# Cross-attention, soft slot routing and a sixteen-expert gated feed-forward layer

A Trainium2 kernel in raw Bass, and a series of changes to it. Each change is traced through the code, then its result is given.

The attention phase runs a software pipeline over 16 batches in which SP, Pool, DVE, ACT and PE each execute the same steps `t`, and step `t` works on keys of batch `b + 3`, values of `b + 2`, maxima of `b + 1` and weights of `b`. Keys and queries are split into three bf16 parts and loaded by SP into one of three `kq` buffers, whose rows from partition 96 up hold ones, the mask parts and the negated maxima. Beside the pipeline the slot embeddings are normalised, scaled and shifted in `slot`, then transposed by PE and copied by ACT into `seT`, which the routing phase multiplies with the normalised tokens. Routing forms the combine and dispatch softmaxes, and the expert phase applies a Gelu-gated feed-forward pass for each expert pair. Within a phase, order between engines comes from explicit semaphores, most of them awaited at counts that grow with the batch index.

## The inputs

The reference program's inputs, by name, type and shape:

~~~text
x: float32 [16, 100, 256]
ctx_1024: float32 [16, 361, 256]
mask_Bx1x1xS2_ff1: float32 [16, 1, 1, 361]
L0_xattn_wq: float32 [256, 256]
L0_xattn_bq: float32 [256]
L0_xattn_wk: float32 [256, 256]
L0_xattn_bk: float32 [256]
L0_xattn_wv: float32 [256, 256]
L0_xattn_bv: float32 [256]
L0_xattn_wo: float32 [256, 256]
L0_xattn_bo: float32 [256]
L0_ffn_norm_g: float32 [256]
L0_ffn_norm_b: float32 [256]
L0_ffn_slot_g: float32 [256]
L0_ffn_slot_b: float32 [256]
L0_ffn_scale: float32 [1]
L0_ffn_slot_embeds: float32 [16, 64, 256]
L0_ffn_Wg: float32 [16, 256, 512]
L0_ffn_bg: float32 [16, 512]
L0_ffn_Wu: float32 [16, 256, 512]
L0_ffn_bu: float32 [16, 512]
L0_ffn_Wd: float32 [16, 512, 256]
L0_ffn_bd: float32 [16, 256]
~~~

## The kernel

This version passes the check below. Parts that the changes do not touch are left out, as marked.

~~~python
from contextlib import ExitStack
import concourse.bass as bass
from concourse import mybir
ALU = mybir.AluOpType
ACT = mybir.ActivationFunctionType
AX = mybir.AxisListType
F32 = mybir.dt.float32
F32R = mybir.dt.float32r
BF16 = mybir.dt.bfloat16
F16 = mybir.dt.float16
P = 128
BANK = 512
B, N, S, D = 16, 100, 361, 256
H = 16
HD = D // H
SCALE_INV = HD ** 0.5
MASK_ADD = 1e9
LN_EPS = 1e-5
E, SL, F = 16, 64, 512
PRODUCTS = [(0, 0), (1, 0), (0, 1), (1, 1), (2, 0), (0, 2)]
KQ_LOADS = 2 * len(PRODUCTS) + 1
ROWS_A = HD * len(PRODUCTS) + 3
ROWS_B = ROWS_A + 2
KC, NKC = 121, 3
KLAST = S - KC * (NKC - 1)
HH = H // 2
HB = HH // 2
NHALF = 2 * NKC
NB = 2 * NHALF
NG = H // 2
NBUF = 3
SLOTS = 14
AT = {
# ... lines 34 to 40 left out
OW = 3 * HD + 1
V_GROUPS = [(0, 2), (2, 3)]
def kc_size(j):
    return KC if j < NKC - 1 else KLAST
def at(ap, b):
    v = ap[bass.ds(b, 1)]
    names = " ".join("abcd"[:len(v.shape) - 1])
    return v.rearrange(f"o {names} -> (o {names.split()[0]}) {' '.join(names.split()[1:])}")
def at_mid(t, b):
    return t[:, bass.ds(b, 1), :].rearrange("p o d -> p (o d)")
# ... lines 51 to 56 left out
SC = E * SL // P
SG = SC // 2
BH = B // 2
ROWS = BH * SL
FC = F // P
# ... lines 62 to 65 left out
SLOTS_RT = 6
AT_RT = {
# ... lines 68 to 72 left out
def attention_phase(nc, ctx, a, keep):
# ... lines 74 to 76 left out
    def sb(name, shape, dt):
        return ctx.enter_context(nc.sbuf_tensor(name, shape, dt))
    def sem(name):
        return ctx.enter_context(nc.semaphore(name))
    def banks(name):
        return [ctx.enter_context(nc.psum_tensor(f"{name}{i}", [P, BANK], F32)) for i in range(2)]
# ... lines 83 to 120 left out
    kq_dram = [nc.dram_tensor(f"kq_parts{i}", [D, 3, S + N], BF16, kind="Internal").ap() for i in range(NBUF)]
    mask_dram = nc.dram_tensor("mask_parts", [B, 3, S], BF16, kind="Internal").ap()
# ... lines 123 to 139 left out
    def steps(eng, step):
        for t in range(-3, 3):
            step(t, t, 0)
        trips = (B - 7) // NBUF
        with eng.Fori(0, trips) as trip:
            for i in range(NBUF):
                step(NBUF * trip + 3 + i, 3 + i, trip)
        for t in range(NBUF * trips + 3, B + 2):
            step(t, t, 0)
# ... lines 149 to 167 left out
    def _(sp):
# ... lines 169 to 181 left out
        sp.wait_ge(mask_stored, 16)
        def step(b, t, trip):
            out, weights, maxima, values, keys = stages(t)
            if maxima:
                m, i = b + 1, (t + 1) % NBUF
                sp.wait_ge(max_hi, m + 1)
                sp.wait_ge(max_lo, m + 1)
                for r in range(2):
                    sp.dma_start(kq[i][ROWS_A + r:ROWS_A + r + 1, :, S:S + N], max_p[:, r, :]).then_inc(maxrow_in, 16)
                if t + 4 < B:
                    sp.wait_ge(v_done, 2 * m + 2)
                    sp.sem_inc(waited, 1)
                    load_ctx(b + 4, (t + 4) % NBUF)
            if keys:
                p, i = b + 3, (t + 3) % NBUF
                if weights:
                    sp.wait_ge(st_done, NB * (b + 1))
                if t < 0:
                    if p < 2:
                        sp.wait_ge(rows_set, p + 1)
                    else:
                        sp.wait_ge(rows_set_pool, 1)
                sp.dma_start(kq[i][3 * 32:ROWS_A, :, 0:S],
                             at(mask_dram, p).rearrange("r (o k) -> r o k", o=1).broadcast_to([3, H, S])
                             ).then_inc(kq_in[i], 16)
                sp.wait_ge(kq_hi, p + 1)
                sp.wait_ge(kq_mid, p + 1)
                sp.wait_ge(kq_lo, p + 1)
                sp.dma_start(kq_dram[i].rearrange("(c p) r k -> p c r k", p=P), kq_p[:]).then_inc(parts_stored, 16)
                sp.wait_ge(parts_stored, 16 * p + 16)
                by_head = kq_dram[i].rearrange("(h d) r k -> d h r k", d=HD)
                for n, (kp, qp) in enumerate(PRODUCTS):
                    rows = slice(HD * n, HD * n + HD)
                    sp.dma_start(kq[i][rows, :, 0:S], by_head[:, :, kp, 0:S]).then_inc(kq_in[i], 16)
                    sp.dma_start(kq[i][rows, :, S:S + N], by_head[:, :, qp, S:S + N]).then_inc(kq_in[i], 16)
        steps(sp, step)
    @block.gpsimd
    def _(pool):
        def residual(lo, hi):
            nc.gpsimd.tensor_tensor(x1_all[:, lo:hi], x_all[:, lo:hi], bo[:].rearrange("p (o d) -> p o d", o=1).broadcast_to([N, hi - lo, D]),
                                    ALU.add).then_inc(base_ready, 1)
        def step(b, t, trip):
            out, weights, maxima, values, keys = stages(t)
            p, n, m = b + 3, b + 2, b + 1
            if keys:
# ... lines 227 to 229 left out
                pool.sem_inc(waited, 1)
                nc.gpsimd.tensor_scalar(var_eps[:], mv[:, 1:2], LN_EPS, None, ALU.add).then_inc(ln_var, 1)
                pool.wait_ge(ln_var, p + 1)
                nc.gpsimd.tensor_tensor(rstd[:], var_eps[:], neg_half[0:N, :], ALU.pow).then_inc(ln_rstd, 1)
            if weights:
                low_part(nc.gpsimd, pool, b, t, pool_halves[0], p_lo_pool)
            if values:
                for g, (j0, j1) in enumerate(V_GROUPS):
                    kn = KC if j1 < NKC else KLAST
                    pool.wait_ge(v_res, 2 * n + g + 1)
                    pool.wait_ge(v_mid, 2 * n + g + 1)
                    nc.gpsimd.tensor_tensor(v_part(v3[(t + 2) % NBUF], 2, j0, j1, kn), v_heads(v_r, j0, j1, kn),
                                            v_part(v3[(t + 2) % NBUF], 1, j0, j1, kn), ALU.subtract).then_inc(v_lo, 1)
            if weights:
                for i in pool_halves[1:]:
                    low_part(nc.gpsimd, pool, b, t, i, p_lo_pool)
            if keys:
                pool.wait_ge(kq_res, p + 1)
                pool.wait_ge(kq_mid, p + 1)
                if t >= -2:
                    pool.wait_ge(parts_stored, 16 * p)
                nc.gpsimd.tensor_tensor(kq_p[:, :, 2, :], kq_r[:], kq_p[:, :, 1, :], ALU.subtract).then_inc(kq_lo, 1)
            if t == -2:
                pool.wait_ge(slot_means, SC)
                nc.gpsimd.tensor_scalar(slot_ve[:], slot_mv[:, :, 1], LN_EPS, None, ALU.add).then_inc(slot_var, 1)
                pool.wait_ge(slot_var, 1)
                nc.gpsimd.tensor_tensor(slot_rs[:], slot_ve[:], neg_half[:].broadcast_to([P, SC]), ALU.pow).then_inc(slot_rstd, 1)
                pool.wait_ge(slot_rstd, 1)
                pool.memset(kq[2][3 * 32:ROWS_B, :, :], 1.0).then_inc(rows_set_pool, 1)
                pool.wait_ge(rows_set_pool, 1)
                pool.wait_ge(vec_in, 32)
                pool.wait_ge(x_in[0], 16)
                residual(0, 4)
            if t in (-1, 0, 1):
                pool.wait_ge(x_in[1], 16)
                residual(4 * t + 8, 4 * t + 12)
            gain, bias = (v[:].rearrange("p (o d) -> p o d", o=1).broadcast_to([P, SC, D]) for v in (slot_g, slot_b))
            if t == B - 3:
                pool.wait_ge(slot_norm, SC)
                pool.wait_ge(slot_gain, 2)
                nc.gpsimd.tensor_tensor(slot[:], slot[:], gain, ALU.mult).then_inc(slot_scaled, 1)
            if t == B - 2:
                pool.wait_ge(slot_scaled, 1)
                nc.gpsimd.tensor_tensor(slot[:], slot[:], bias, ALU.add).then_inc(slot_ready, 1)
        steps(pool, step)
    @block.vector
    def _(dve):
        for i in range(NBUF):
            dve.memset(v3[i][:, :, :, 3 * HD:OW], 1.0).then_inc(ones_set, 1)
        dve.wait_ge(mask_ld, 16)
        nc.vector.tensor_scalar(mask_f[:], mask_in[:], -1.0, MASK_ADD * SCALE_INV, ALU.add, ALU.mult).then_inc(mask_step, 1)
        dve.wait_ge(mask_step, 1)
        nc.vector.tensor_copy(mask_p[:, 0, :], mask_f[:]).then_inc(mask_step, 1)
        dve.wait_ge(mask_step, 2)
        nc.vector.tensor_tensor(mask_r[:], mask_f[:], mask_p[:, 0, :], ALU.subtract).then_inc(mask_step, 1)
        dve.wait_ge(mask_step, 3)
        nc.vector.tensor_copy(mask_p[:, 1, :], mask_r[:]).then_inc(mask_step, 1)
        dve.wait_ge(mask_step, 4)
        nc.vector.tensor_tensor(mask_p[:, 2, :], mask_r[:], mask_p[:, 1, :], ALU.subtract).then_inc(mask_done, 1)
        def slot_embeddings():
            dve.wait_ge(slot_in, 16 * 6)
            nc.vector.tensor_scalar(slot_g[:], slot_g[:], scale[:], None, ALU.mult).then_inc(slot_gain, 1)
            nc.vector.tensor_scalar(slot_b[:], slot_b[:], scale[:], None, ALU.mult).then_inc(slot_gain, 1)
            for j in range(SC):
                nc.vector.bn_stats(slot_st[:, j, :], slot[:, j, :]).then_inc(slot_stats, 1)
            for j in range(SC):
                dve.wait_ge(slot_stats, j + 1)
                nc.vector.bn_aggr(slot_mv[:, j, :], slot_st[:, j, :]).then_inc(slot_means, 1)
            dve.wait_ge(slot_means, SC)
            dve.wait_ge(slot_rstd, 1)
            for j in range(SC):
                nc.vector.tensor_scalar(slot[:, j, :], slot[:, j, :], slot_mv[:, j, 0:1], slot_rs[:, j:j + 1], ALU.subtract, ALU.mult).then_inc(slot_norm, 1)
        def part(s, b, t, trip):
            out, weights, maxima, values, keys = stages(t)
            p, n, m = b + 3, b + 2, b + 1
            def head_maxima(h):
                dve.wait_ge(s_done, H * m + h + 1)
                if h == 0 and t >= 0:
                    dve.wait_ge(maxT_done, m)
                nc.vector.tensor_reduce(head_max[:, h:h + 1], rows_ps[h % 2][0:N, 0:S], AX.X, ALU.max).then_inc(max_ready, 1)
            def value_rest(g):
                j0, j1 = V_GROUPS[g]
# ... lines 312 to 318 left out
                if maxima and s == AT["max"] + h // AT["heads"]:
                    head_maxima(h)
            for i in dve_halves:
                if weights and s == AT["low"] + 2 * i:
                    low_part(nc.vector, dve, b, t, i, p_lo_dve)
            if s == AT["ln"] and keys:
                dve.wait_ge(x_in[0 if t < 1 else 1], 16)
                if t >= -2:
                    dve.wait_ge(ln_rstd, p)
                nc.vector.bn_stats(stats[:], at_mid(x_all, p)).then_inc(ln_stats, 1)
                dve.wait_ge(ln_stats, p + 1)
                dve.sem_inc(waited, 1)
                nc.vector.bn_aggr(mv[:], stats[:]).then_inc(ln_mv, 1)
            if s == AT["xl"] and keys:
                dve.wait_ge(ln_rstd, p + 1)
                if t >= -2:
                    dve.wait_ge(xlT_done, p)
                nc.vector.tensor_scalar(xl[:], at_mid(x_all, p), mv[:, 0:1], rstd[:], ALU.subtract, ALU.mult).then_inc(xl_ready, 1)
                if t < -1:
                    dve.memset(kq[p][3 * 32:ROWS_B, :, :], 1.0).then_inc(rows_set, 1)
            if s == AT["sum"] and out:
                dve.wait_ge(pv_done, NHALF * b)
                if t >= 2:
                    dve.wait_ge(attn_ready, b - 1)
                for g in range(2):
                    hs = slice(HH * g, HH * g + HH)
                    nc.vector.tensor_reduce(o_sum[:, hs, :], o_ps[g][:, :, 0:3 * HD].rearrange("p h (r d) -> p h d r", r=3),
                                            AX.X, ALU.add).then_inc(osum_ready, 1)
                    nc.vector.reciprocal(r_den[:, hs], o_ps[g][:, :, 3 * HD]).then_inc(rden_ready, 1)
            if s == AT["att_n"] and out:
                dve.wait_ge(osum_ready, 2 * b)
                dve.wait_ge(rden_ready, 2 * b)
                if t >= 2:
                    dve.wait_ge(att_ready, b - 1)
                nc.vector.tensor_tensor(att_n[:], o_sum[:], r_den[:].rearrange("p (h o) -> p h o", o=1).broadcast_to([N, H, HD]),
                                        ALU.mult).then_inc(attn_ready, 1)
            if s == AT["att"] and out:
                dve.wait_ge(attn_ready, b)
                dve.wait_ge(vec_in, 32)
                if t >= 2:
                    dve.wait_ge(attT_done, b - 1)
                nc.vector.tensor_tensor(att[:], att_n[:].rearrange("p h d -> p (h d)"), bv[:], ALU.add).then_inc(att_ready, 1)
            if s == AT["kq_res"] and keys:
                dve.wait_ge(kq_hi, p + 1)
                if t >= -2:
                    dve.wait_ge(kq_lo, p)
                nc.vector.tensor_tensor(kq_r[:], kq_f[:], kq_p[:, :, 0, :], ALU.subtract).then_inc(kq_res, 1)
            if s == AT["x1"] and out:
                dve.wait_ge(y_done, b)
                dve.wait_ge(base_ready, 1 if t == 1 else 4)
                nc.vector.tensor_tensor(at_mid(x1_all, b - 1), y_ps, at_mid(x1_all, b - 1), ALU.add).then_inc(x1_ready, 1)
            if s == AT["max_parts"] and maxima:
                dve.wait_ge(maxT_done, m + 1)
                if t >= 0:
                    dve.wait_ge(maxrow_in, 32 * m)
                nc.vector.tensor_scalar(max_p[:, 0, :], maxT_ps, -1.0, None, ALU.mult).then_inc(max_hi, 1)
                dve.wait_ge(max_hi, m + 1)
                nc.vector.scalar_tensor_tensor(max_p[:, 1, :], maxT_ps, -1.0, max_p[:, 0, :], ALU.mult, ALU.subtract).then_inc(max_lo, 1)
            for g in range(2):
                if s == AT["v_res"][g] and values:
# ... lines 379 to 387 left out
    def _(act):
# ... lines 389 to 395 left out
        act.dma_start(bo[:], a["bo"].partition_broadcast(N)).then_inc(vec_in, 16)
        act.dma_start(slot[:], a["slot_embeds"].rearrange("(j two) s d -> (two s) j d", two=2)).then_inc(slot_in, 16)
        for t, n, rows in ((slot_g, "slot_g", P), (slot_b, "slot_b", P), (scale, "scale", P), (keep["norm_g"], "norm_g", N), (keep["norm_b"], "norm_b", N)):
            act.dma_start(t[:], a[n].partition_broadcast(rows)).then_inc(slot_in, 16)
        act.wait_ge(bias_in, 32)
        def part(s, b, t, trip):
            out, weights, maxima, values, keys = stages(t)
            p, n, m = b + 3, b + 2, b + 1
            def keys_out(c):
                act.wait_ge(k_done, 2 * p + c + 1)
                if t >= -2:
                    act.wait_ge(kq_res, p)
                nc.scalar.activation(kq_f[:, c, 0:S], k_ps[c], ACT.Identity, bias=bk[:, c:c + 1]).then_inc(k_f_ready, 1)
            def value_hi(g):
                j0, j1 = V_GROUPS[g]
# ... lines 411 to 431 left out
            if keys:
# ... lines 433 to 440 left out
                if s == AT["q_out"]:
                    act.wait_ge(q_done, p + 1)
                    for c in range(2):
                        nc.scalar.activation(kq_f[:, c, S:S + N], q_ps[:, c, :], ACT.Identity, bias=bq[:, c:c + 1]).then_inc(q_f_ready, 1)
                if s == AT["kq_hi"]:
                    act.wait_ge(k_f_ready, 2 * p + 2)
# ... lines 447 to 450 left out
                if s == AT["kq_mid"]:
                    act.wait_ge(kq_res, p + 1)
                    nc.scalar.activation(kq_p[:, :, 1, :], kq_r[:], ACT.Copy).then_inc(kq_mid, 1)
            if out and s == AT["attT_out"]:
                act.wait_ge(attT_done, b)
                if t >= 2:
                    act.wait_ge(y_done, b - 1)
                nc.scalar.activation(attT[:], attT_ps, ACT.Copy).then_inc(attT_ready, 1)
            if values:
                for g in range(2):
                    if s == AT["v_hi"][g]:
                        value_hi(g)
                    if s == AT["v_mid"][g]:
                        value_mid(g)
        def step(b, t, trip):
            for s in range(SLOTS):
                part(s + SLOTS, b - 1, t - 1, trip)
                part(s, b, t, trip)
            if t == B - 1:
                for g in range(SC // 2):
                    act.wait_ge(seT_done, g + 1)
                    nc.scalar.activation(seT[:, :, 2 * g * P:(2 * g + 2) * P], rows_ps[g % 2][:, :].rearrange("p (c s) -> p c s", c=2),
                                         ACT.Copy).then_inc(seT_ready, 1)
        steps(act, step)
    @block.tensor
    def _(pe):
        pe.wait_ge(keep["ident_set"], 2)
        pe.wait_ge(ones_set, NBUF)
        def part(s, b, t, trip):
            out, weights, maxima, values, keys = stages(t)
            p, n, m = b + 3, b + 2, b + 1
            def scores(h):
                if h == 0:
                    turn = trip + (t + 1) // NBUF
                    pe.wait_ge(kq_in[(t + 1) % NBUF], 16 * KQ_LOADS * (turn + 1))
                    if t >= 0:
                        pe.wait_ge(max_lo, m)
                if h >= 2 or t >= 0:
                    pe.wait_ge(max_ready, H * m + h - 1)
                k = kq[(t + 1) % NBUF]
                nc.tensor.matmul(rows_ps[h % 2][0:N, 0:S], k[0:ROWS_A, h, S:S + N], k[0:ROWS_A, h, 0:S],
                                 start=True, stop=True).then_inc(s_done, 1)
            def scores_t(u):
# ... lines 494 to 499 left out
                for e in range(HB):
                    h = (u % 4) * HB + e
                    mm = nc.tensor.matmul(cols_ps[u % 2][0:kn, e * N:e * N + N], kq[t % NBUF][0:ROWS_B, h, j * KC:j * KC + kn],
                                          kq[t % NBUF][0:ROWS_B, h, S:S + N], start=True, stop=True)
                mm.then_inc(st_done, 1)
# ... lines 505 to 575 left out
            if out:
                if s == AT["attT"]:
# ... lines 578 to 583 left out
                    for c in range(2):
                        mm = nc.tensor.transpose(attT_ps[:, c, :], att[:, c * P:(c + 1) * P], ident[0:N, 0:N])
                    mm.then_inc(attT_done, 1)
                if s == AT["y"]:
                    if t == 1:
                        pe.wait_ge(w_in["o"], 16)
                    pe.wait_ge(attT_ready, b)
                    for kc in range(2):
                        mm = nc.tensor.matmul(y_ps, attT[:, kc, :], w["o"][:, kc, :], start=(kc == 0), stop=(kc == 1))
                    mm.then_inc(y_done, 1)
            for j in range(NKC):
                if values and s == AT["v"][j]:
                    values_proj(j)
            if maxima:
                if s == AT["maxT"]:
                    pe.wait_ge(max_ready, H * (m + 1))
                    nc.tensor.transpose(maxT_ps, head_max[:], ident[0:N, 0:N]).then_inc(maxT_done, 1)
            if weights and s - AT["pv"] in range(0, 2 * NHALF, 2):
                weighted((s - AT["pv"]) // 2)
        def step(b, t, trip):
            for s in range(SLOTS):
                part(s + SLOTS, b - 1, t - 1, trip)
                part(s, b, t, trip)
            if t == B - 1:
                pe.wait_ge(slot_ready, 1)
                pe.wait_ge(max_lo, B)
                for g in range(SC // 2):
                    if g >= 2:
                        pe.wait_ge(seT_ready, g - 1)
                    for c in range(2):
                        for j in range(2):
                            mm = nc.tensor.transpose(rows_ps[g % 2][:, (2 * c + j) * P:(2 * c + j + 1) * P], slot[:, 2 * g + j, c * P:(c + 1) * P], ident[:])
                    mm.then_inc(seT_done, 1)
        steps(pe, step)
def routing_phase(nc, ctx, a, keep):
    x1_all, xn_all, ident, neg_half, seT = keep["x1"], keep["xn"], keep["ident"], keep["neg_half"], keep["seT"]
    norm_g, norm_b = keep["norm_g"], keep["norm_b"]
    combine_dram, dispatch_dram = keep["combine_dram"], keep["dispatch_dram"]
    def sb(name, shape, dt):
        return ctx.enter_context(nc.sbuf_tensor(name, shape, dt))
    def sem(name):
        return ctx.enter_context(nc.semaphore(name))
    def psum(name, shape):
        return ctx.enter_context(nc.psum_tensor(name, shape, F32))
    bank_x = psum("rt_x", [P, BANK])
    logits = psum("rt_logits", [P, 2, BANK])
    lT_ps = psum("rt_lT", [P, 2, BANK])
    out_ps = psum("rt_out", [P, 2, BANK])
    xnT_ps = bank_x[:, 0:2 * N].rearrange("p (c n) -> p c n", c=2)
    st, mv, ve, rs = sb("rt_st", [N, 6], F32), sb("rt_mv", [N, 2], F32), sb("rt_ve", [N, 1], F32), sb("rt_rs", [N, 1], F32)
    st2, mv2, ve2, rs2 = sb("rt_st2", [N, 6], F32), sb("rt_mv2", [N, 2], F32), sb("rt_ve2", [N, 1], F32), sb("rt_rs2", [N, 1], F32)
    y1, y2, y3, xn = (sb(f"rt_{n}", [N, D], F32) for n in ("y1", "y2", "y3", "xn"))
    xnT = sb("rt_xnT", [P, 2, N], F32)
    neg_max, z_tok, e_comb = sb("neg_max", [N, 1], F32), sb("z_tok", [N, 1], F32), sb("e_comb", [N, E * SL], F32)
    l_sb = sb("l_sb", [N, E * SL], F32)
    neg_max_s, z_slot, rz_slot = sb("neg_max_s", [P, SC], F32), sb("z_slot", [P, SC], F32), sb("rz_slot", [P, SC], F32)
    e_disp, disp_n = sb("e_disp", [P, SC, N], F32), sb("disp_n", [P, SC, N], F32)
    combT, dispT = keep["combT"], keep["dispT"]
    l1_stats, l1_mv, l1_ve, l1_rs, l1_ready = (sem("l1_" + n) for n in ("stats", "mv", "ve", "rs", "ready"))
# ... lines 643 to 649 left out
    def steps(eng, step):
        for t in range(-2, 3):
            step(t, t)
        with eng.Fori(3, B - 2) as b:
            step(b, 3)
        for t in range(B - 2, B + 2):
            step(t, t)
# ... lines 657 to 661 left out
    def _(sp):
        def step(b, t):
            weights, exps, logit, norm = stages(t)
            if t == B - 2:
                sp.wait_ge(disp_stored, 16 * (B - 3))
                sp.dma_start(keep["disp"][:, 0:BH], dispatch_dram[0, :, 0:BH]).then_inc(keep["disp_first"][0], 16)
            if weights:
                sp.wait_ge(combT_ready, 2 * b)
                sp.dma_start(combine_dram[:, :, bass.ds(b - 1, 1), :].rearrange("j p o n -> p j (o n)"), combT[:]).then_inc(comb_stored, 16)
                sp.wait_ge(dispT_ready, 2 * b)
                sp.dma_start(dispatch_dram[:, :, bass.ds(b - 1, 1), :].rearrange("j n o s -> n j (o s)"),
                             dispT[:].rearrange("n (j s) -> n j s", j=SC)).then_inc(disp_stored, 16)
        steps(sp, step)
    @block.gpsimd
    def _(pool):
        def step(b, t):
            weights, exps, logit, norm = stages(t)
            p = b + 2
            if weights:
                pool.wait_ge(edisp_ready, SC * b)
                pool.wait_ge(rzs_ready, b)
                if t >= 2:
                    pool.wait_ge(dispT_done, 2 * (b - 1))
                nc.gpsimd.tensor_tensor(disp_n[:], e_disp[:], rz_slot[:].rearrange("p (j o) -> p j o", o=1).broadcast_to([P, SC, N]),
                                        ALU.mult).then_inc(dispn_ready, 1)
            if norm:
                pool.wait_ge(l1_mv, p + 1)
                pool.sem_inc(waited, 1)
                nc.gpsimd.tensor_scalar(ve[:], mv[:, 1:2], LN_EPS, None, ALU.add).then_inc(l1_ve, 1)
                pool.wait_ge(l1_ve, p + 1)
                if t >= -1:
                    pool.wait_ge(l1_ready, p)
                nc.gpsimd.tensor_tensor(rs[:], ve[:], neg_half[0:N, :], ALU.pow).then_inc(l1_rs, 1)
                pool.wait_ge(l2_mv, p + 1)
                pool.sem_inc(waited, 1)
                nc.gpsimd.tensor_scalar(ve2[:], mv2[:, 1:2], LN_EPS, None, ALU.add).then_inc(l2_ve, 1)
                pool.wait_ge(l2_ve, p + 1)
                if t >= -1:
                    pool.wait_ge(l2_n, p)
                nc.gpsimd.tensor_tensor(rs2[:], ve2[:], neg_half[0:N, :], ALU.pow).then_inc(l2_rs, 1)
            if t in (-1, 0):
                load_gate_up(pool, a, keep, t + 1, 0)
            if t == 1:
                load_hidden_bias(pool, a, keep)
                for e in range(2):
                    load_down(pool, a, keep, e, 0)
        steps(pool, step)
    @block.vector
    def _(dve):
        def part(s, b, t):
# ... lines 712 to 722 left out
            if weights and s == AT_RT["rz_slot"]:
                dve.wait_ge(edisp_ready, SC * b)
                if t >= 2:
                    dve.wait_ge(dispn_ready, b - 1)
                nc.vector.reciprocal(rz_slot[:], z_slot[:]).then_inc(rzs_ready, 1)
            for g in range(2):
# ... lines 729 to 733 left out
                if exps and s == AT_RT["slotmax"][g]:
                    dve.wait_ge(lT_done, 2 * b + g + 1)
                    if t >= 1:
                        dve.wait_ge(edisp_ready, SC * b)
                    nc.vector.tensor_reduce(neg_max_s[:, SG * g:SG * g + SG], lT_ps[:, g, 0:SG * N].rearrange("p (j n) -> p j n", j=SG),
                                            AX.X, ALU.max, negate=True).then_inc(slotmax_ready, 1)
# ... lines 740 to 744 left out
            if norm and s == AT_RT["ln2"]:
                dve.wait_ge(l1_rs, p + 1)
                nc.vector.tensor_scalar(y1[:], at_mid(x1_all, p), mv[:, 0:1], rs[:], ALU.subtract, ALU.mult).then_inc(l1_ready, 1)
                dve.wait_ge(l1_ready, p + 1)
                nc.vector.bn_stats(st2[:], y1[:]).then_inc(l2_stats, 1)
# ... lines 750 to 752 left out
            if norm and s == AT_RT["ln3"]:
                dve.wait_ge(l2_rs, p + 1)
                nc.vector.tensor_scalar(y2[:], y1[:], mv2[:, 0:1], rs2[:], ALU.subtract, ALU.mult).then_inc(l2_n, 1)
                dve.wait_ge(l2_n, p + 1)
                nc.vector.tensor_tensor(y3[:], y2[:], norm_g[:], ALU.mult).then_inc(l2_g, 1)
                dve.wait_ge(l2_g, p + 1)
                if t >= -1:
                    dve.wait_ge(xnT_done, p)
                    dve.wait_ge(xn_kept, p)
                nc.vector.tensor_tensor(xn[:], y3[:], norm_b[:], ALU.add).then_inc(xn_ready, 1)
        def step(b, t):
            for s in range(SLOTS_RT):
# ... lines 765 to 770 left out
    def _(act):
        def part(s, b, t):
            weights, exps, logit, norm = stages(t)
            n = b + 1
            if exps and s == AT_RT["lcopy"]:
                act.wait_ge(logits_done, b + 1)
                if t >= 1:
                    act.wait_ge(lT_done, 2 * b)
                    act.wait_ge(tokmax_ready, b)
                    act.wait_ge(ecomb_ready, b)
                nc.scalar.activation(l_sb[:], logits[0:N, :, :].rearrange("p a b -> p (a b)"), ACT.Copy).then_inc(lcopy_ready, 1)
            if exps and s == AT_RT["e_comb"]:
                act.wait_ge(tokmax_ready, b + 1)
                if t >= 1:
                    act.wait_ge(combT_done, 2 * b)
                    act.wait_ge(rz_ready, b)
                nc.scalar.activation(e_comb[:], l_sb[:], ACT.Exp, bias=neg_max[:],
                                     accum_out=z_tok[:]).then_inc(ecomb_ready, 1)
            for g in range(2):
                if weights and s == AT_RT["combT_out"][g]:
                    act.wait_ge(combT_done, 2 * (b - 1) + g + 1)
                    if t >= 2:
                        act.wait_ge(comb_stored, 16 * (b - 1))
                    nc.scalar.activation(combT[:, SG * g:SG * g + SG, :], out_ps[:, g, 0:SG * N].rearrange("p (j n) -> p j n", j=SG),
                                         ACT.Copy).then_inc(combT_ready, 1)
                if exps and s == AT_RT["e_disp"][g]:
                    act.wait_ge(slotmax_ready, 2 * b + g + 1)
                    for j in range(SG * g, SG * g + SG):
                        if t >= 1:
                            act.wait_ge(dispn_ready, b)
                            act.wait_ge(rzs_ready, b)
                        nc.scalar.activation(e_disp[:, j, :], lT_ps[:, g, (j % SG) * N:(j % SG) * N + N], ACT.Exp,
                                             bias=neg_max_s[:, j:j + 1], accum_out=z_slot[:, j:j + 1]).then_inc(edisp_ready, 1)
            if logit and s == AT_RT["xnT_out"]:
                act.wait_ge(xn_ready, n + 1)
                act.sem_inc(waited, 1)
                nc.scalar.activation(at_mid(xn_all, n), xn[:], ACT.Copy).then_inc(xn_kept, 1)
                act.wait_ge(xnT_done, n + 1)
                if t >= 0:
                    act.wait_ge(logits_done, n)
                nc.scalar.activation(xnT[:], xnT_ps, ACT.Copy).then_inc(xnT_ready, 1)
# ... lines 812 to 819 left out
    def _(pe):
        def part(s, b, t):
            weights, exps, logit, norm = stages(t)
            n = b + 1
            for g in range(2):
                if weights and s == AT_RT["combT"][g]:
                    pe.wait_ge(ecomb_ready, b)
                    if t >= 2:
                        pe.wait_ge(dispT_ready, 2 * (b - 2) + g + 1)
                    for j in range(SG):
                        s0 = (g * SG + j) * P
                        mm = nc.tensor.transpose(out_ps[:, g, j * N:(j + 1) * N], e_comb[:, s0:s0 + P], ident[0:N, 0:N])
                    mm.then_inc(combT_done, 1)
                if exps and s == AT_RT["lT"][g]:
                    pe.wait_ge(lcopy_ready, b + 1)
                    if t >= 1:
                        pe.wait_ge(edisp_ready, SC * (b - 1) + SG * g + SG)
                    for j in range(SG):
                        s0 = (g * SG + j) * P
                        mm = nc.tensor.transpose(lT_ps[:, g, j * N:(j + 1) * N], l_sb[:, s0:s0 + P], ident[0:N, 0:N])
                    mm.then_inc(lT_done, 1)
                if weights and s == AT_RT["dispT"][g]:
                    pe.wait_ge(dispn_ready, b)
                    pe.wait_ge(combT_ready, 2 * (b - 1) + g + 1)
                    for j in range(SG):
                        mm = nc.tensor.transpose(out_ps[0:N, g, j * P:(j + 1) * P], disp_n[:, g * SG + j, :], ident[:])
                    mm.then_inc(dispT_done, 1)
            if logit and s == AT_RT["xnT"]:
                pe.wait_ge(xn_ready, n + 1)
                if t >= 0:
                    pe.wait_ge(xnT_ready, n)
                for c in range(2):
                    mm = nc.tensor.transpose(xnT_ps[:, c, :], xn[:, c * P:(c + 1) * P], ident[0:N, 0:N])
                mm.then_inc(xnT_done, 1)
            if logit and s == AT_RT["logits"]:
                pe.wait_ge(xnT_ready, n + 1)
                if t >= 0:
                    pe.wait_ge(lcopy_ready, n)
                for g in range(2):
                    for c in range(2):
                        mm = nc.tensor.matmul(logits[0:N, g, :], xnT[:, c, :], seT[:, c, g * BANK:(g + 1) * BANK], start=(c == 0), stop=(c == 1))
                mm.then_inc(logits_done, 1)
# ... lines 862 to 866 left out
def expert_weights(nc, ctx):
    def sb(name, shape, dt):
        return ctx.enter_context(nc.sbuf_tensor(name, shape, dt))
    def sems(name):
        return [ctx.enter_context(nc.semaphore(f"{name}{e}")) for e in range(2)]
    return {
# ... lines 873 to 880 left out
        "bias_in": ctx.enter_context(nc.semaphore("bias_in")),
# ... lines 882 to 900 left out
def expert_phase(nc, ctx, a, keep, out):
    acc, xn_all, rz = keep["x1"], keep["xn"], keep["rz"]
    combine_dram, dispatch_dram = keep["combine_dram"], keep["dispatch_dram"]
    def sb(name, shape, dt):
        return ctx.enter_context(nc.sbuf_tensor(name, shape, dt))
    def sem(name):
        return ctx.enter_context(nc.semaphore(name))
    def psum(name, shape):
        return ctx.enter_context(nc.psum_tensor(name, shape, F32))
# ... lines 910 to 938 left out
    def _(sp):
        sp.wait_ge(keep["disp_stored"], 16 * B)
        sp.dma_start(disp[:, BH:B], dispatch_dram[0, :, BH:B]).then_inc(keep["disp_first"][1], 16)
        def step(pair, first, last):
            for h in range(2):
                for e in range(2):
                    u = 4 * pair + 2 * h + e
                    sp.wait_ge(eo_ready, 2 * u + 2)
                    sp.sem_inc(waited, 1)
                    if not first:
                        sp.wait_ge(comb_done, 4 * (2 * pair + h - 1))
                    dst = eo_pair[h][e * SL:(e + 1) * SL].rearrange("s (t two) d -> s t two d", two=2)
                    for odd in range(2):
                        sp.dma_start(dst[:, :, odd, :], eo[e][odd * SL:(odd + 1) * SL]).then_inc(eo_moved[h][e], 16)
        pairs(sp, step)
        for rounds, lo, hi in ((4 * E - 4, 0, BH), (4 * E - 2, BH, BH + 4), (4 * E, BH + 4, B)):
            sp.wait_ge(acc_ready, rounds)
            sp.dma_start(out[lo:hi].rearrange("b n d -> n b d"), acc[:, lo:hi]).then_inc(out_stored, 16)
        sp.wait_ge(out_stored, 48)
    @block.gpsimd
    def _(pool):
        pool.wait_ge(keep["comb_stored"], 16 * B)
        pool.wait_ge(keep["disp_stored"], 16 * B)
        pool.dma_start(comb[:], combine_dram[0]).then_inc(comb_in, 16)
        def step(pair, first, last):
            if not last:
                for e in range(2):
                    pool.wait_ge(wl_ready[e], pair + 1)
                    pool.sem_inc(waited, 1)
                    load_gate_up(pool, a, keep, e, pair + 1)
                pool.wait_ge(slots_done, 4 * (2 * pair + 2))
                pool.sem_inc(waited, 1)
                for h in range(2):
                    hb = slice(BH * h, BH * h + BH)
                    pool.dma_start(disp[:, hb], at(dispatch_dram, pair + 1)[:, hb]).then_inc(disp_in[h], 16)
            if not first:
                pool.wait_ge(comb_done, 8 * pair)
                pool.sem_inc(waited, 1)
                pool.dma_start(comb[:], at(combine_dram, pair)).then_inc(comb_in, 16)
            if not last:
                for e in range(2):
                    pool.wait_ge(eo_ready, 2 * (4 * pair + 2 + e) + 2)
                    pool.sem_inc(waited, 1)
                    load_down(pool, a, keep, e, pair + 1)
        pairs(pool, step)
# ... lines 984 to 986 left out
    def _(dve):
# ... lines 988 to 994 left out
        def combine_add(hs, h, r, start):
# ... lines 996 to 998 left out
            for i in range(2):
                b = BH * h + 2 * r + i
                add = nc.vector.scalar_tensor_tensor(acc[:, b, :], mix_ps[1 - r % 2][0:N, i * D:(i + 1) * D], rz[:, b:b + 1], acc[:, b, :],
                                                     ALU.mult, ALU.add)
            add.then_inc(acc_ready, 1)
        for r in range(4):
            slots_lo(0, 0, r)
        def step(pair, first, last):
            for h in range(2):
# ... lines 1008 to 1010 left out
                for e in range(2):
                    u = 2 * hs + e
                    for c in range(FC):
# ... lines 1014 to 1017 left out
                        nc.vector.scalar_tensor_tensor(hid[e][:, c, :], up_ps[c % 2][:], bu_col(bgu, pair, e, c), gate[c % 2][:],
                                                       ALU.add, ALU.mult).then_inc(hid_ready, 1)
                        r = 2 * e + c // 2
                        if c % 2 == 0 and nxt:
# ... lines 1022 to 1025 left out
                    for g in range(2):
# ... lines 1027 to 1030 left out
                        nc.vector.tensor_tensor(eo[e][:, 2 * g:2 * g + 2, :], down_ps[g][:],
                                                bd[e][:].rearrange("p (o d) -> p o d", o=1).broadcast_to([P, 2, D]), ALU.add).then_inc(eo_ready, 1)
                    if h == 1 and not last:
                        weights_lo(nc, dve, keep, e, pair + 1)
# ... lines 1035 to 1039 left out
    def _(act):
        act.wait_ge(bias_in, 32)
        def slots_hi(hs, h, r, first):
            m, bs = slots_round(r)
            act.wait_ge(slots_done, 4 * hs + r + 1)
            if not first:
                act.wait_ge(up_done, FC * (2 * hs - 2))
            dst = slot_h[h][:, m, :, bs[0]:bs[-1] + 1, :].rearrange("p e b s -> p b e s")
            nc.scalar.activation(dst, mix_ps[r % 2][:, :].rearrange("p (b e s) -> p b e s", b=4, e=2), ACT.Copy).then_inc(sh_ready, 1)
        for r in range(4):
            slots_hi(0, 0, r, True)
        def step(pair, first, last):
            for h in range(2):
                hs = 2 * pair + h
                nxt = not (last and h == 1)
                for e in range(2):
                    u = 2 * hs + e
                    for c in range(FC):
                        act.wait_ge(gate_done, FC * u + c + 1)
                        if not (first and h == 0 and e == 0 and c < 2):
                            act.wait_ge(hid_ready, FC * u + c - 1)
                        act.sem_inc(waited, 1)
                        nc.scalar.activation(gate[c % 2][:], gate_ps[c % 2][:], ACT.Gelu, bias=bg_col(bgu, pair, e, c)).then_inc(gelu_ready, 1)
                        if c % 2 == 0 and nxt:
                            slots_hi(hs + 1, 1 - h, 2 * e + c // 2, first and h == 0)
                    if h == 1 and not last:
                        act.wait_ge(up_done, FC * u + FC)
                        weights_hi(nc, act, keep, e, pair + 1)
        pairs(act, step)
# ... lines 1069 to 1148 left out
def build(nc, a, out):
    with ExitStack() as ctx:
        keep = {
            "x1": ctx.enter_context(nc.sbuf_tensor("x1", [N, B, D], F32)),
            "xn": ctx.enter_context(nc.sbuf_tensor("xn", [N, B, D], F32)),
            "ident": ctx.enter_context(nc.sbuf_tensor("ident", [P, P], F32)),
            "neg_half": ctx.enter_context(nc.sbuf_tensor("neg_half", [P, 1], F32)),
            "ident_set": ctx.enter_context(nc.semaphore("ident_set")),
            "seT": ctx.enter_context(nc.sbuf_tensor("seT", [P, 2, E * SL], F32)),
            "norm_g": ctx.enter_context(nc.sbuf_tensor("norm_g", [N, D], F32)),
            "norm_b": ctx.enter_context(nc.sbuf_tensor("norm_b", [N, D], F32)),
            "rz": ctx.enter_context(nc.sbuf_tensor("rz", [N, B], F32)),
            "comb_stored": ctx.enter_context(nc.semaphore("comb_stored")),
            "disp_stored": ctx.enter_context(nc.semaphore("disp_stored")),
            "waited": ctx.enter_context(nc.semaphore("waited")),
            "combine_dram": nc.dram_tensor("combine", [SC, P, B, N], F32, kind="Internal").ap(),
            "dispatch_dram": nc.dram_tensor("dispatch", [SC, N, B, P], F32, kind="Internal").ap(),
        }
        zero_set = ctx.enter_context(nc.semaphore("zero_set"))
        with nc.Block() as block:
            @block.gpsimd
            def _(pool):
                ident = keep["ident"]
                pool.memset(keep["neg_half"][:], -0.5).then_inc(keep["ident_set"], 1)
                pool.memset(ident[:], 0.0).then_inc(zero_set, 1)
                pool.wait_ge(zero_set, 1)
                pool.affine_select(out=ident[:], in_=ident[:], compare_op=ALU.not_equal, fill=1.0, base=0,
                                   pattern=[[-1, P]], channel_multiplier=1).then_inc(keep["ident_set"], 1)
# ... lines 1177 to 1179 left out
        keep["combT"] = ctx.enter_context(nc.sbuf_tensor("combT", [P, SC, N], F32))
        keep["dispT"] = ctx.enter_context(nc.sbuf_tensor("dispT", [N, E * SL], F32))
# ... lines 1182 to 1185 left out
def kernel(**inputs):
# ... lines 1187 to 1205 left out
    a = {n[3:]: nc.dram_tensor(n, v.shape, mybir.dt.from_np(v.dtype), kind="ExternalInput").ap() for n, v in arrays.items()}
    out = nc.dram_tensor("out_x", (B, N, D), F32, kind="ExternalOutput").ap()
# ... lines 1208 to 1211 left out
~~~

## The check

Each version is built for the chip and then run in the instruction-level simulator with its race detector on. The run must end, and the outputs must be finite and agree with the reference within bounds. A version can fail by a data race (a PSUM bank conflict among them), a semaphore race, a deadlock, NaN or inf, wrong values, a read of memory that it has not written, or a refusal by the build. The simulator fills memory that was never written with NaN and refuses most reads of bytes that still belong to an earlier tile.

## Change 1, to the kernel above

~~~diff
--- before.py
+++ after.py
@@ -260,17 +260,15 @@
                 pool.wait_ge(vec_in, 32)
                 pool.wait_ge(x_in[0], 16)
                 residual(0, 4)
+                pool.wait_ge(slot_norm, SC)
+                pool.wait_ge(slot_gain, 2)
+                gain, bias = (v[:].rearrange("p (o d) -> p o d", o=1).broadcast_to([P, SC, D]) for v in (slot_g, slot_b))
+                nc.gpsimd.tensor_tensor(slot[:], slot[:], gain, ALU.mult).then_inc(slot_scaled, 1)
+                pool.wait_ge(slot_scaled, 1)
+                nc.gpsimd.tensor_tensor(slot[:], slot[:], bias, ALU.add).then_inc(slot_ready, 1)
             if t in (-1, 0, 1):
                 pool.wait_ge(x_in[1], 16)
                 residual(4 * t + 8, 4 * t + 12)
-            gain, bias = (v[:].rearrange("p (o d) -> p o d", o=1).broadcast_to([P, SC, D]) for v in (slot_g, slot_b))
-            if t == B - 3:
-                pool.wait_ge(slot_norm, SC)
-                pool.wait_ge(slot_gain, 2)
-                nc.gpsimd.tensor_tensor(slot[:], slot[:], gain, ALU.mult).then_inc(slot_scaled, 1)
-            if t == B - 2:
-                pool.wait_ge(slot_scaled, 1)
-                nc.gpsimd.tensor_tensor(slot[:], slot[:], bias, ALU.add).then_inc(slot_ready, 1)
         steps(pool, step)
     @block.vector
     def _(dve):
@@ -466,10 +464,10 @@
             for s in range(SLOTS):
                 part(s + SLOTS, b - 1, t - 1, trip)
                 part(s, b, t, trip)
-            if t == B - 1:
+            if t == -1:
                 for g in range(SC // 2):
                     act.wait_ge(seT_done, g + 1)
-                    nc.scalar.activation(seT[:, :, 2 * g * P:(2 * g + 2) * P], rows_ps[g % 2][:, :].rearrange("p (c s) -> p c s", c=2),
+                    nc.scalar.activation(seT[:, :, 2 * g * P:(2 * g + 2) * P], cols_ps[g % 2][:, :].rearrange("p (c s) -> p c s", c=2),
                                          ACT.Copy).then_inc(seT_ready, 1)
         steps(act, step)
     @block.tensor
@@ -604,16 +602,16 @@
             for s in range(SLOTS):
                 part(s + SLOTS, b - 1, t - 1, trip)
                 part(s, b, t, trip)
-            if t == B - 1:
+            if t == -1:
                 pe.wait_ge(slot_ready, 1)
-                pe.wait_ge(max_lo, B)
                 for g in range(SC // 2):
                     if g >= 2:
                         pe.wait_ge(seT_ready, g - 1)
                     for c in range(2):
                         for j in range(2):
-                            mm = nc.tensor.transpose(rows_ps[g % 2][:, (2 * c + j) * P:(2 * c + j + 1) * P], slot[:, 2 * g + j, c * P:(c + 1) * P], ident[:])
+                            mm = nc.tensor.transpose(cols_ps[g % 2][:, (2 * c + j) * P:(2 * c + j + 1) * P], slot[:, 2 * g + j, c * P:(c + 1) * P], ident[:])
                     mm.then_inc(seT_done, 1)
+                pe.wait_ge(seT_ready, SC // 2)
         steps(pe, step)
 def routing_phase(nc, ctx, a, keep):
     x1_all, xn_all, ident, neg_half, seT = keep["x1"], keep["xn"], keep["ident"], keep["neg_half"], keep["seT"]
~~~

The change scales and shifts `slot` on Pool at `t == -2` and moves the `seT` transposes and copies from `t == B - 1` in `rows_ps` to `t == -1` in `cols_ps`. Two things are to be checked: whether Pool's early wait on `slot_norm` can be met without work that Pool issues later, and whether both `cols_ps` banks are free of other accesses from the transposes until `seT_ready` reaches `SC // 2`.

`SC` is 16·64/128 = 8. In `slot_embeddings` DVE issues the two `slot_gain` multiplies, then the eight `bn_aggr` that count `slot_means`. It then waits only for `slot_means` at 8 and `slot_rstd` at 1 before the eight instructions that count `slot_norm`. Pool at `t == -2` first waits for `slot_means` at 8 and issues the `pow` that raises `slot_rstd`, above the new `pool.wait_ge(slot_norm, SC)`. What DVE still needs is therefore already in Pool's queue.

`cols_ps` takes the scores of batch `b`. In PE's step at `t == -1` the two `part` calls carry `b` = -2 and -1, which name no batch, so no score matmul into `cols_ps` and no reader of such scores precedes. The transposes of `g` = 2 and 3 reuse a bank only after `seT_ready` reaches 1 and 2, and each ACT copy waits for `seT_done` at `g + 1`. `pe.wait_ge(seT_ready, SC // 2)` then holds PE until all four copies have read the banks, and batch 0's scores in `cols_ps` come after it in PE's queue.

Verdict: it passes the check.

Result: the version passed the check.

## Change 2, on top of change 1

~~~diff
--- before.py
+++ after.py
@@ -197,10 +197,10 @@
                 if weights:
                     sp.wait_ge(st_done, NB * (b + 1))
                 if t < 0:
-                    if p < 2:
-                        sp.wait_ge(rows_set, p + 1)
+                    if p == 0:
+                        sp.wait_ge(rows_set, 1)
                     else:
-                        sp.wait_ge(rows_set_pool, 1)
+                        sp.wait_ge(rows_set_pool, p)
                 sp.dma_start(kq[i][3 * 32:ROWS_A, :, 0:S],
                              at(mask_dram, p).rearrange("r (o k) -> r o k", o=1).broadcast_to([3, H, S])
                              ).then_inc(kq_in[i], 16)
@@ -249,14 +249,18 @@
                 if t >= -2:
                     pool.wait_ge(parts_stored, 16 * p)
                 nc.gpsimd.tensor_tensor(kq_p[:, :, 2, :], kq_r[:], kq_p[:, :, 1, :], ALU.subtract).then_inc(kq_lo, 1)
+            if t == -3:
+                pool.wait_ge(kq_lo, p + 1)
+                pool.memset(kq[1][3 * 32:ROWS_B, :, :], 1.0).then_inc(rows_set_pool, 1)
+                pool.wait_ge(rows_set_pool, 1)
             if t == -2:
+                pool.wait_ge(kq_lo, p + 1)
+                pool.memset(kq[2][3 * 32:ROWS_B, :, :], 1.0).then_inc(rows_set_pool, 1)
+                pool.wait_ge(rows_set_pool, 2)
                 pool.wait_ge(slot_means, SC)
                 nc.gpsimd.tensor_scalar(slot_ve[:], slot_mv[:, :, 1], LN_EPS, None, ALU.add).then_inc(slot_var, 1)
                 pool.wait_ge(slot_var, 1)
                 nc.gpsimd.tensor_tensor(slot_rs[:], slot_ve[:], neg_half[:].broadcast_to([P, SC]), ALU.pow).then_inc(slot_rstd, 1)
-                pool.wait_ge(slot_rstd, 1)
-                pool.memset(kq[2][3 * 32:ROWS_B, :, :], 1.0).then_inc(rows_set_pool, 1)
-                pool.wait_ge(rows_set_pool, 1)
                 pool.wait_ge(vec_in, 32)
                 pool.wait_ge(x_in[0], 16)
                 residual(0, 4)
@@ -332,8 +336,8 @@
                 if t >= -2:
                     dve.wait_ge(xlT_done, p)
                 nc.vector.tensor_scalar(xl[:], at_mid(x_all, p), mv[:, 0:1], rstd[:], ALU.subtract, ALU.mult).then_inc(xl_ready, 1)
-                if t < -1:
-                    dve.memset(kq[p][3 * 32:ROWS_B, :, :], 1.0).then_inc(rows_set, 1)
+                if t == -3:
+                    dve.memset(kq[0][3 * 32:ROWS_B, :, :], 1.0).then_inc(rows_set, 1)
             if s == AT["sum"] and out:
                 dve.wait_ge(pv_done, NHALF * b)
                 if t >= 2:
@@ -602,8 +606,9 @@
             for s in range(SLOTS):
                 part(s + SLOTS, b - 1, t - 1, trip)
                 part(s, b, t, trip)
-            if t == -1:
+            if t == B - 1:
                 pe.wait_ge(slot_ready, 1)
+                pe.wait_ge(max_lo, B)
                 for g in range(SC // 2):
                     if g >= 2:
                         pe.wait_ge(seT_ready, g - 1)
~~~

The change moves the `kq[1]` memset to Pool, puts both Pool memsets before the slot statistics, and has PE issue the `seT` transposes at `t == B - 1`. Two things are to be checked: whether `rows_set_pool` at `p` means that the memset of `kq[p]` has finished, and whether ACT's wait on `seT_done` at `t == -1` can be met by transposes that PE issues at that point.

Pool's `kq[1]` memset raises `rows_set_pool` to 1 and Pool waits for 1. Its `kq[2]` memset raises it to 2 and Pool waits for 2. SP waits for `p`, so 1 covers `kq[1]` and 2 covers `kq[2]`, while `kq[0]` is covered by `rows_set` at 1. The first place holds.

ACT's `if t == -1:` block still waits for `seT_done` at 1. The only increments of `seT_done` are PE's, now under `if t == B - 1:`, after all of PE's work through `t` = 15 and after `pe.wait_ge(max_lo, B)`, which needs 16.

ACT's queue is strict FIFO, as the Trainium skill's "PSUM — Partial Sum Buffer" states, so ACT issues nothing for `b` = 0. `kq_mid` gets at most the three increments of batches 0 to 2. SP's `sp.wait_ge(kq_mid, p + 1)` for batch 3 needs 4, so the key and query parts of batch 3 are never loaded. PE's `scores` for that batch waits for `kq_in[0]` at 16·13·2 = 416, and `max_lo` cannot reach 16. PE never reaches the transposes, and ACT waits on PE forever.

Verdict: it deadlocks.

Result: the version deadlocked.

~~~text
DeadlockException: Deadlock detected!
simulate(): machine quiescent with 17 timeline(s) still parked — deadlock:
  core 0 I-148: parked on SemWait { wait: SyncWait { sync_type: semaphore, id: 162, ant_name: Some("max_hi"), wait_mode: sem_ge_imm, wait_value: Some(2), wait_reg: None }, receive_overhead_ns: 0 }
  core 0 I-2021: parked on SemWait { wait: SyncWait { sync_type: semaphore, id: 114, ant_name: Some("seT_done"), wait_mode: sem_ge_imm, wait_value: Some(1), wait_reg: None }, receive_overhead_ns: 8 }
  core 0 I-2023: parked on DeviceAcquire { device: Engine { engine: Activation, component: WAIT_STAGE }, role: OTHER, parts: DeviceParts { mask: 65535, mode: 0 } }
  core 0 I-2025: parked on DeviceAcquire { device: Engine { engine: Activation, component: WAIT_STAGE }, role: OTHER, parts: DeviceParts { mask: 65535, mode: 0 } }
[cut]
~~~

## Change 3, on top of change 1

~~~diff
--- before.py
+++ after.py
@@ -197,10 +197,10 @@
                 if weights:
                     sp.wait_ge(st_done, NB * (b + 1))
                 if t < 0:
-                    if p < 2:
-                        sp.wait_ge(rows_set, p + 1)
+                    if p == 0:
+                        sp.wait_ge(rows_set, 1)
                     else:
-                        sp.wait_ge(rows_set_pool, 1)
+                        sp.wait_ge(rows_set_pool, p)
                 sp.dma_start(kq[i][3 * 32:ROWS_A, :, 0:S],
                              at(mask_dram, p).rearrange("r (o k) -> r o k", o=1).broadcast_to([3, H, S])
                              ).then_inc(kq_in[i], 16)
@@ -249,14 +249,18 @@
                 if t >= -2:
                     pool.wait_ge(parts_stored, 16 * p)
                 nc.gpsimd.tensor_tensor(kq_p[:, :, 2, :], kq_r[:], kq_p[:, :, 1, :], ALU.subtract).then_inc(kq_lo, 1)
+            if t == -3:
+                pool.wait_ge(kq_lo, p + 1)
+                pool.memset(kq[1][3 * 32:ROWS_B, :, :], 1.0).then_inc(rows_set_pool, 1)
+                pool.wait_ge(rows_set_pool, 1)
             if t == -2:
+                pool.wait_ge(kq_lo, p + 1)
+                pool.memset(kq[2][3 * 32:ROWS_B, :, :], 1.0).then_inc(rows_set_pool, 1)
+                pool.wait_ge(rows_set_pool, 2)
                 pool.wait_ge(slot_means, SC)
                 nc.gpsimd.tensor_scalar(slot_ve[:], slot_mv[:, :, 1], LN_EPS, None, ALU.add).then_inc(slot_var, 1)
                 pool.wait_ge(slot_var, 1)
                 nc.gpsimd.tensor_tensor(slot_rs[:], slot_ve[:], neg_half[:].broadcast_to([P, SC]), ALU.pow).then_inc(slot_rstd, 1)
-                pool.wait_ge(slot_rstd, 1)
-                pool.memset(kq[2][3 * 32:ROWS_B, :, :], 1.0).then_inc(rows_set_pool, 1)
-                pool.wait_ge(rows_set_pool, 1)
                 pool.wait_ge(vec_in, 32)
                 pool.wait_ge(x_in[0], 16)
                 residual(0, 4)
@@ -332,8 +336,8 @@
                 if t >= -2:
                     dve.wait_ge(xlT_done, p)
                 nc.vector.tensor_scalar(xl[:], at_mid(x_all, p), mv[:, 0:1], rstd[:], ALU.subtract, ALU.mult).then_inc(xl_ready, 1)
-                if t < -1:
-                    dve.memset(kq[p][3 * 32:ROWS_B, :, :], 1.0).then_inc(rows_set, 1)
+                if t == -3:
+                    dve.memset(kq[0][3 * 32:ROWS_B, :, :], 1.0).then_inc(rows_set, 1)
             if s == AT["sum"] and out:
                 dve.wait_ge(pv_done, NHALF * b)
                 if t >= 2:
~~~

The change moves the `kq[1]` memset from DVE to Pool, places the `kq[2]` memset before the slot statistics, and drops Pool's own wait on `slot_rstd`. Two things are to be checked: whether `rows_set_pool` reaching `p` means that the memset of `kq[p]` is finished before SP loads into it, and whether every reader of `slot_rs` is still ordered after the `pow` that writes it.

Pool's `kq[1]` memset at `t == -3` is the first increment of `rows_set_pool`, and Pool waits for 1 before going on. The `kq[2]` memset at `t == -2` is the second, followed by a wait for 2. Each increment fires on completion, and there are only these two. SP waits for `p`: 1 before the loads into `kq[1]`, 2 before those into `kq[2]`, and `rows_set` at 1 after DVE's memset of `kq[0]`. Pool reaches each memset after `kq_lo` at `p + 1`, which needs from SP's steps only the stores of earlier batches, so no circle forms. The waits on both sides of each memset also keep its partitions 96 to 100 apart from neighbouring Pool instructions.

`slot_rs` is written by the `pow` that raises `slot_rstd`. Its reader is DVE's `tensor_scalar` with `slot_rs[:, j:j + 1]`, and `dve.wait_ge(slot_rstd, 1)` stands above it. Pool's next instructions, `residual(0, 4)`, touch `x1_all`, `x_all` and `bo`, and Pool's multiply of `slot` waits for `slot_norm` at 8, which DVE posts after that wait. The dropped wait ordered no reader.

Verdict: it passes the check.

Result: the version passed the check.

## Change 4, on top of change 3

~~~diff
--- before.py
+++ after.py
@@ -336,8 +336,8 @@
                 if t >= -2:
                     dve.wait_ge(xlT_done, p)
                 nc.vector.tensor_scalar(xl[:], at_mid(x_all, p), mv[:, 0:1], rstd[:], ALU.subtract, ALU.mult).then_inc(xl_ready, 1)
-                if t == -3:
-                    dve.memset(kq[0][3 * 32:ROWS_B, :, :], 1.0).then_inc(rows_set, 1)
+                if t < -1:
+                    dve.memset(kq[p][3 * 32:ROWS_B, :, :], 1.0).then_inc(rows_set, 1)
             if s == AT["sum"] and out:
                 dve.wait_ge(pv_done, NHALF * b)
                 if t >= 2:
~~~

The change has DVE memset the rows of `kq[p]` at both `t == -3` and `t == -2`, while Pool still sets those of `kq[1]` and `kq[2]`. Two things are to be checked: whether the DVE and Pool memsets of `kq[1]` are ordered against each other, and whether SP's loads into `kq[1]`, released by `rows_set_pool`, start only after the DVE memset has finished.

Pool's memset of `kq[1]` is issued at `t == -3`, and Pool waits for `rows_set_pool` at 1 before entering `t` = -2. There it issues the `pow` that raises `ln_rstd` to 2. DVE's memset of `kq[1]`, with `p` = 1, stands after `dve.wait_ge(ln_rstd, p + 1)`, which is 2. The two memsets are therefore ordered, Pool's first and DVE's second.

SP at `t` = -2 takes the `else` branch with `p` = 1 and waits for `rows_set_pool` at 1, which Pool's memset alone satisfies. DVE's memset raises `rows_set` to 2, but SP's only wait on that semaphore is `sp.wait_ge(rows_set, 1)`, met by `kq[0]`. SP's earlier waits, `kq_hi`, `kq_mid` and `kq_lo` at 1 and `parts_stored` at 16, all concern batch 0, and those at 2 come after the mask load.

The DMA of the mask parts into `kq[i][3 * 32:ROWS_A, :, 0:S]`, partitions 96 to 98 of `kq[1]`, can thus run before or during DVE's memset of partitions 96 to 100. The two writes are unordered, and a late memset turns the mask rows into ones.

Verdict: it fails with a data race.

Result: the version failed with a data race.

~~~text
RaceCondition: Single-core race (core 0)
WRITE(kq1) without proper synchronization with prior op WRITE(kq1) which is DVE instruction #19, but this WRITE is only synchronized with DVE instructions through #13. The current op is SDMA packets on HWDGE queue of SP (qSPDynamicHW) engines 0,1,2 (#22 on engine 0).
Prior Instruction I-794 : DVE Memset out=[dt.bfloat16@kq1_set+708096:[[7376, 5], [1, 7376]]] mode=Const constant=16256  update:S[rows_set]++1
Current Instruction I-103 :  SP DMACopy wait:S[rows_set_pool]>=1 out=[dt.bfloat16@kq1_set+708096:[[7376, 3], [461, 16], [1, 361]]] in=[dt.bfloat16@mask_parts_set+1083:[[361, 3], [0, 16], [1, 361]]] queue=qSPDynamicHW mode=Copy oob_is_err=True cce_op=AluOpType.bypass single_packet=False ant_dge_precooked=True  update:S[kq_in1]+=16
~~~

## Change 5, on top of change 1

~~~diff
--- before.py
+++ after.py
@@ -602,8 +602,9 @@
             for s in range(SLOTS):
                 part(s + SLOTS, b - 1, t - 1, trip)
                 part(s, b, t, trip)
-            if t == -1:
+            if t == B - 1:
                 pe.wait_ge(slot_ready, 1)
+                pe.wait_ge(max_lo, B)
                 for g in range(SC // 2):
                     if g >= 2:
                         pe.wait_ge(seT_ready, g - 1)
~~~

The change moves PE's transposes of `slot` into `cols_ps` from `t == -1` to `t == B - 1` behind a wait on `max_lo`, leaving ACT's copies into `seT` at `t == -1`. Two things are to be checked: whether the last readers of `cols_ps` have finished when the transposes overwrite it, and whether PE can reach those transposes while ACT waits on `seT_done` at `t == -1`.

The added `pe.wait_ge(max_lo, B)` counts DVE's `scalar_tensor_tensor`, which reads `maxT_ps` and writes `max_p[:, 1, :]`. It concerns no reader of `cols_ps`. Whether those readers have finished at `t == B - 1` never comes into play, because PE does not get that far.

ACT at `t == -1` waits `act.wait_ge(seT_done, g + 1)` with `g` = 0, so for 1. Every increment of `seT_done` comes from the `mm.then_inc(seT_done, 1)` that PE now issues only after the parts of its step `t` = 15 and after `max_lo` reaches 16.

On the way PE must issue the `y` matmuls of `b` = 1, behind `pe.wait_ge(attT_ready, b)`, so for 1. `attT_ready` is raised only by ACT's copy of `attT_ps`, and for `b` = 1 ACT issues it in step 1 or later. ACT's queue is in order, so that copy stands behind the wait on `seT_done` at `t == -1`. ACT holds at `seT_done` 0 of 1 for PE, PE cannot pass `attT_ready` 0 of 1 without ACT, and the circle is closed.

Verdict: it deadlocks.

Result: the version deadlocked.

~~~text
DeadlockException: Deadlock detected!
simulate(): machine quiescent with 17 timeline(s) still parked — deadlock:
  core 0 I-148: parked on SemWait { wait: SyncWait { sync_type: semaphore, id: 162, ant_name: Some("max_hi"), wait_mode: sem_ge_imm, wait_value: Some(2), wait_reg: None }, receive_overhead_ns: 0 }
  core 0 I-2019: parked on SemWait { wait: SyncWait { sync_type: semaphore, id: 114, ant_name: Some("seT_done"), wait_mode: sem_ge_imm, wait_value: Some(1), wait_reg: None }, receive_overhead_ns: 8 }
  core 0 I-2021: parked on DeviceAcquire { device: Engine { engine: Activation, component: WAIT_STAGE }, role: OTHER, parts: DeviceParts { mask: 65535, mode: 0 } }
  core 0 I-2023: parked on DeviceAcquire { device: Engine { engine: Activation, component: WAIT_STAGE }, role: OTHER, parts: DeviceParts { mask: 65535, mode: 0 } }
[cut]
~~~
